# A change to a kernel

A Trainium2 kernel in Tile for eight cores. Each change is traced through the code before it is run; then its result is given, and at the end why.

## The inputs

From the reference program:

~~~python
kernel_name = 'mk_macaron_d1_jaxref_r8_7181f5'
~~~

The reference program's inputs, by name, type and shape, before any split over the cores:

~~~text
L0_attn_x: bfloat16 [8, 512, 128]
L0_attn_W_q: bfloat16 [128, 128]
L0_attn_W_k: bfloat16 [128, 128]
L0_attn_W_v: bfloat16 [128, 128]
L0_attn_W_o: bfloat16 [128, 128]
L0_ffn_ln1_g: bfloat16 [128]
L0_ffn_ln1_b: bfloat16 [128]
L0_ffn_Wqkv: bfloat16 [128, 384]
L0_ffn_bqkv: bfloat16 [384]
L0_ffn_Wo: bfloat16 [128, 128]
L0_ffn_bo: bfloat16 [128]
L0_ffn_ln2_g: bfloat16 [128]
L0_ffn_ln2_b: bfloat16 [128]
L0_ffn_gate_w: bfloat16 [128, 8]
L0_ffn_W1: bfloat16 [8, 128, 512]
L0_ffn_b1: bfloat16 [8, 512]
L0_ffn_W2: bfloat16 [8, 512, 128]
L0_ffn_b2: bfloat16 [8, 128]
L0_ffn_rW1: bfloat16 [128, 512]
L0_ffn_rb1: bfloat16 [512]
L0_ffn_rW2: bfloat16 [512, 128]
L0_ffn_rb2: bfloat16 [128]
L0_ffn_coef_w: bfloat16 [128, 2]
L0_ffn_coef_b: bfloat16 [2]
~~~

## The kernel

This version passes the check below.

~~~python
import math
import numpy as np
import concourse.bass as bass
from concourse import mybir
BF = mybir.dt.bfloat16
F32 = mybir.dt.float32
F16 = mybir.dt.float16
F32R = mybir.dt.float32r
AF = mybir.ActivationFunctionType
ALU = mybir.AluOpType
AX = mybir.AxisListType
PSUM = bass.MemoryType.PSUM
ACT = mybir.EngineType.Activation
PE = mybir.EngineType.PE
NT, H, E, EPS = 4, 16, 8, 1e-5
SCALE = 1.0 / math.sqrt(8.0)
ORDER = (8, 0, 1, 2, 3, 4, 5, 6, 7)
def input_shard_spec():
    return {"L0_attn_x": (("core_a", "core_b", "hbm"), None, None)}
def _rope_tables():
    pos = np.arange(512, dtype=np.float32)[:, None]
    fr = np.exp(-math.log(10000.0) * np.arange(0, 8, 2, dtype=np.float32) / 8).astype(np.float32)
    ang = (pos * fr).astype(np.float32)
    c, s = np.cos(ang).astype(np.float32), np.sin(ang).astype(np.float32)
    C = np.repeat(c, 2, axis=1)
    S = np.stack([-s, s], -1).reshape(512, 8)
    f = lambda a: a.reshape(128, NT, 8)
    return np.stack([f(C), f(S)], 1)
def kernel(tc, ins, outs):
    nc = tc.nc
    P = "L0_ffn_"
    V, G, A, T = nc.vector, nc.gpsimd, nc.scalar, nc.tensor
    out = outs[0]
    eye = np.eye(128, dtype=np.float32)
    rope_d = nc.inline_tensor(_rope_tables(), name="rope_tab")
    tab_d = nc.inline_tensor(np.ascontiguousarray(np.stack([eye, eye - np.float32(1 / 128)], 1)), name="eye_tab")
    def row(ap):
        return ap.rearrange("(a d) -> a d", a=1)
    def col(ap):
        return ap.rearrange("(d a) -> d a", a=1)
    with tc.tile_pool(name="cst", bufs=1) as cst, tc.tile_pool(name="wk", bufs=2) as wk, \
            tc.tile_pool(name="big", bufs=1) as big, tc.tile_pool(name="pp", bufs=8) as pp, tc.tile_pool(name="pr", bufs=8) as pr, \
            tc.tile_pool(name="ring", bufs=3, space=PSUM) as ring, tc.tile_pool(name="op", bufs=1, space=PSUM) as op, \
            tc.tile_pool(name="sd", bufs=1, space=PSUM) as sd:
        def ps(dt=F32, shape=None):
            return ring.tile(shape or [128, 2, 512], dt, name="ring")
        def ot():
            return op.tile([128, 512], F32, name="o")
        def side(dt=F32):
            return sd.tile([128, 512 if dt == F32 else 1024], dt, name="side")[:]
        xb = [cst.tile([128, 2, 128], BF, name="xb%d" % h) for h in range(2)]
        xr = ins["L0_attn_x"][0].rearrange("(p t) d -> p t d", p=128)
        for h in range(2):
            nc.sync.dma_start(xb[h][:], xr[:, 2 * h:2 * h + 2, :])
        tab = cst.tile([128, 2, 128], F32, name="tab")
        nc.scalar.dma_start(tab[:], tab_d[:])
        idf, imj = tab[:, 0, :], tab[:, 1, :]
        gbb = cst.tile([128, 4], BF, name="gbb")
        nc.scalar.dma_start(gbb[:, 0:1], col(ins[P + "ln1_g"][:]))
        nc.scalar.dma_start(gbb[:, 2:3], col(ins[P + "ln1_b"][:]))
        wqkv = cst.tile([128, 384], BF, name="wqkv")
        nc.sync.dma_start(wqkv[:], ins[P + "Wqkv"][:, :])
        bqkv = cst.tile([1, 384], BF, name="bqkv")
        nc.scalar.dma_start(bqkv[:], row(ins[P + "bqkv"][:]))
        nc.sync.dma_start(gbb[:, 1:2], col(ins[P + "ln2_g"][:]))
        nc.sync.dma_start(gbb[:, 3:4], col(ins[P + "ln2_b"][:]))
        b1r = cst.tile([128, 9, 512], BF, name="b1r")
        w1 = cst.tile([128, 9, 512], BF, name="w1")
        w2 = cst.tile([128, 9, 4, 128], BF, name="w2")
        nc.sync.dma_start(w1[:, 8, :], ins[P + "rW1"][:, :])
        for e0 in range(0, 8, 4):
            nc.sync.dma_start(w1[:, e0:e0 + 4, :], ins[P + "W1"][e0:e0 + 4].rearrange("e d f -> d e f"))
        nc.sync.dma_start(b1r[:, 8, :], row(ins[P + "rb1"][:]).to_broadcast([128, 512]))
        nc.sync.dma_start(b1r[:, 0:8, :], ins[P + "b1"][:, :].rearrange("(a e) f -> a e f", a=1).to_broadcast([128, 8, 512]))
        wo = cst.tile([128, 128], BF, name="wo")
        nc.sync.dma_start(wo[:], ins[P + "Wo"][:, :])
        bo = cst.tile([128, 128], BF, name="bo")
        G.memset(bo[:], 0.0)
        nc.sync.dma_start(bo[0:1, :], row(ins[P + "bo"][:]))
        gcw = cst.tile([128, 10], BF, name="gcw")
        nc.sync.dma_start(gcw[:, 0:8], ins[P + "gate_w"][:, :])
        nc.sync.dma_start(gcw[:, 8:10], ins[P + "coef_w"][:, :])
        gcb = cst.tile([1, 10], BF, name="gcb")
        V.memset(gcb[:], 0.0)
        nc.sync.dma_start(gcb[:, 8:10], row(ins[P + "coef_b"][:]))
        nc.sync.dma_start(w2[:, 8], ins[P + "rW2"][:, :].rearrange("(t f) d -> f t d", f=128))
        for e0 in range(0, 8, 4):
            nc.sync.dma_start(w2[:, e0:e0 + 4].rearrange("f e t d -> f (e t) d"),
                              ins[P + "W2"][e0:e0 + 4].rearrange("e (t f) d -> f (e t) d", f=128))
        b2 = cst.tile([128, 128], BF, name="b2")
        rb2 = cst.tile([128, 128], BF, name="rb2")
        G.memset(b2[:], 0.0)
        G.memset(rb2[:], 0.0)
        nc.sync.dma_start(b2[0:8, :], ins[P + "b2"][:, :])
        nc.sync.dma_start(rb2[0:1, :], row(ins[P + "rb2"][:]))
        rope = cst.tile([128, 2, NT, 8], F32, name="rope")
        nc.sync.dma_start(rope[:], rope_d[:])
        wat = cst.tile([128, 4, 128], BF, name="wat")
        for i, n in enumerate(("W_q", "W_k", "W_v", "W_o")):
            nc.sync.dma_start(wat[:, i, :], ins["L0_attn_" + n][:, :])
        mhalf = cst.tile([128, 4], F32, name="mhalf")
        V.memset(mhalf[:], -0.5)
        ohs = [cst.tile([128, 2, 128], F16, name="ohs%d" % h) for h in range(2)]
        for h in range(2):
            G.memset(ohs[h][:], 0.0)
        ones = cst.tile([128, 128], F16, name="ones")
        V.memset(ones[:], 1.0)
        onei = cst.tile([1, 128], F16, name="onei")
        V.memset(onei[:], 1.0 / 128)
        N = [[cst.tile([128, 2, H, 32], F16, name="N%d%d" % (h, t)) for t in range(2)] for h in range(2)]
        VA = [cst.tile([128, 2, H, 16], F16, name="VA%d" % h) for h in range(2)]
        VF = [cst.tile([128, 2, H, 32], F32R, name="VF%d" % h) for h in range(2)]
        for h, W in ((0, V), (1, G)):
            for t in range(2):
                W.memset(N[h][t][:, :, :, 24:32], 0.0)
                W.memset(N[h][t][:, 1, :, 24:25], 1.0)
            W.memset(VF[h][:].bitcast(F32), 0.0)
            W.memset(VF[h][:, :, 0:H:2, 8:9].bitcast(F32), 1.0)
            W.memset(VF[h][:, :, 1:H:2, 24:25].bitcast(F32), 1.0)
        onec = cst.tile([128, 1], F32, name="onec")
        V.memset(onec[:], 1.0)
        flag = cst.tile([128, 6, 32], F32, name="flag")
        def flat(a):
            return a.rearrange("p t d -> p (t d)")
        def ln_a(x, m, a, nm="bnmv"):
            mv = wk.tile([128, 2, 2], F32, name=nm)
            for t in range(2):
                st = wk.tile([128, 6], F32, name="bnst")
                V.bn_stats(st[:], x[:, t, :])
                V.bn_aggr(mv[:, t, :], st[:])
            return mv, rsq(mv, m, a, "a")
        def rsq(mv, m, a, nm):
            v = wk.tile([128, 2], F32, name="rsv" + nm)
            r = wk.tile([128, 2], F32, name="rsr" + nm)
            V.tensor_scalar(v[:], mv[:, :, 1], m, a, ALU.mult, ALU.add)
            G.tensor_tensor(r[:], v[:], mhalf[:, 0:2], op=ALU.pow)
            return r
        def x_hat(x, mv, xh):
            r = rsq(mv, 1.0, EPS, "b")
            for t in range(2):
                G.tensor_scalar(xh[:, t, :], x[:, t, :], mv[:, t, 0:1], r[:, t:t + 1], ALU.subtract, ALU.mult)
        def ln_b(x, mr):
            mv, r = mr
            y = wk.tile([128, 2, 128], F32, name="nrm")
            for t in range(2):
                V.tensor_scalar(y[:, t, :], x[:, t, :], mv[:, t, 0:1], r[:, t:t + 1], ALU.subtract, ALU.mult)
            return y
        def run(g):
            for _ in g:
                pass
        class Side:
            def __init__(self, *gens, skip=0):
                self.gens, self.skip = list(gens), skip
            def step(self):
                if self.skip:
                    self.skip -= 1
                    return None
                while self.gens:
                    try:
                        return next(self.gens[0])
                    except StopIteration:
                        self.gens.pop(0)
                return None
            def flush(self):
                while self.gens:
                    run(self.gens.pop(0))
        def hilo(y, off, tag, al=None):
            p = (al or side)()[:, 0:256]
            for t in range(2):
                last = T.transpose(p[:, 128 * t:128 * t + 128], y[:, t, :], idf)
            hi = wk.tile([128, 256], F16, name="hi" + tag)
            lo = wk.tile([128, 256], F16, name="lo" + tag)
            V.tensor_scalar(hi[:], p[:, 0:256], off, None, ALU.add)
            V.scalar_tensor_tensor(lo[:], p[:, 0:256], off, hi[:], ALU.add, ALU.subtract)
            return hi, lo, last.ins
        pool_last = []
        def build(p, h, t, ff, act, safe):
            nb = N[h][t]
            q3 = p[:, 0:256].rearrange("p (h d) -> p h d", d=8)
            v3 = p[:, 256:384].rearrange("p (h d) -> p h d", d=8)
            if not ff:
                m1 = wk.tile([128, 32, 8], F32, name="rm1")
                m2 = wk.tile([128, 32, 8], F32, name="rm2")
                tt = 2 * h + t
                V.tensor_tensor(m1[:], q3, rope[:, 0, tt:tt + 1, :].to_broadcast([128, 32, 8]), op=ALU.mult)
                s4 = q3.rearrange("p h (i two) -> p h i two", two=2)
                m4 = m2[:].rearrange("p h (i two) -> p h i two", two=2)
                r4 = rope[:, 1, tt:tt + 1, :].rearrange("p a (i two) -> p a i two", two=2)
                for z in range(2):
                    V.tensor_tensor(m4[:, :, :, z], s4[:, :, :, 1 - z], r4[:, :, :, z].to_broadcast([128, 32, 4]), op=ALU.mult)
                V.tensor_tensor(m1[:], m1[:], m2[:], op=ALU.add)
                q3 = m1[:]
            nall = nb[:].rearrange("p s h c -> p (s h) c")
            if not (act and t == 1 and ff):
                V.tensor_copy(nall[:, :, 0:8], q3)
            G.tensor_copy(nb[:, 0, :, 8:16], nb[:, 0, :, 0:8])
            pool_last.append(G.tensor_copy(nb[:, 1, :, 16:24], nb[:, 1, :, 0:8]).ins)
            if not safe:
                sq = wk.tile([128, H, 8], F32, name="sq")
                cc = wk.tile([128, H], F32, name="cc")
                V.scalar_tensor_tensor(sq[:], nb[:, 0, :, 0:8], -0.5 if ff else -0.35, nb[:, 0, :, 0:8], ALU.mult, ALU.mult)
            V.tensor_tensor(nb[:, 0, :, 16:24], q3[:, 0:16, :], nb[:, 0, :, 0:8], op=ALU.subtract)
            if not safe:
                V.tensor_reduce(cc[:], sq[:], axis=AX.X, op=ALU.add)
            V.tensor_tensor(nb[:, 1, :, 8:16], q3[:, 16:32, :], nb[:, 1, :, 0:8], op=ALU.subtract)
            if safe:
                V.memset(nb[:, 0, :, 24:25], 0.0)
            else:
                V.tensor_copy(nb[:, 0, :, 24], cc[:])
            cp = (lambda o, i: A.activation(o, i, AF.Copy)) if act else V.tensor_copy
            if ff and not safe:
                cp(VF[h][:, t, 0:H:2, 0:8], v3[:, 0:H:2, :])
                cp(VF[h][:, t, 1:H:2, 16:24], v3[:, 1:H:2, :])
            else:
                cp(VA[h][:, t, :, 0:8], v3)
        def prep(x, h, kind, xh, wts, act, r1, out, mid=None, safe=False, pm=None):
            ff = kind == "f"
            ring1 = lambda: ps()[:, 0, :]
            ring16 = lambda: ps(F16, [128, 2, 1024])[:, 0, :]
            side16 = lambda: side(F16)
            if pm is None:
                pm = (side, (side, ring1 if r1 and ff else side), (side16, ring16 if r1 else side16))
            both = pm[1][0] is not pm[1][1]
            mr = ln_a(x, 1.0 + EPS if ff else 1.0, EPS * EPS if ff else EPS, "bnmvp")
            if mid:
                yield
            y = ln_b(x, mr)
            yield
            yield
            hi, lo, last = hilo(y, 1.0 if ff else 0.0, "a", pm[0])
            yield None if ff else last
            QT = wk.tile([128, 8, 256], F16, name="QT%d" % h)
            out.append(QT)
            whi, wlo = wts
            pq = []
            for t in range(2):
                sl = slice(128 * t, 128 * t + 128)
                p = pm[1][t]()
                T.matmul(p[:, 0:384], hi[:, sl], whi, start=True, stop=False)
                last = T.matmul(p[:, 0:384], lo[:, sl], whi, start=False, stop=wlo is None)
                if wlo is not None:
                    last = T.matmul(p[:, 0:384], hi[:, sl], wlo, start=False, stop=True)
                pq.append(p)
                if t == 0 and not both:
                    build(p, h, t, ff, act, safe)
                yield last.ins if t else None
            if both:
                if act and ff:
                    A.activation(N[h][1][:].rearrange("p s h c -> p (s h) c")[:, :, 0:8], pq[1][:, 0:256].rearrange("p (h d) -> p h d", d=8), AF.Copy)
                for t in range(2):
                    build(pq[t], h, t, ff, act, safe)
            else:
                build(pq[1], h, 1, ff, act, safe)
            yield
            for t in range(2):
                sl = slice(128 * t, 128 * t + 128)
                nf = N[h][t][:].rearrange("p s h c -> p (s h c)")
                pt = pm[2][t]()
                for b in range(8):
                    last = T.transpose(pt[:, 128 * b:128 * b + 128], nf[:, 128 * b:128 * b + 128], idh[:])
                pv = pt[:].rearrange("p (b q) -> p b q", b=8)
                if act and t == 0:
                    A.activation(QT[:, :, sl], pv, AF.Copy)
                else:
                    V.tensor_copy(QT[:, :, sl], pv)
                if t and xh is not None:
                    x_hat(x, mr[0], xh)
                yield last.ins if t else None
        def s_batch(QTs, u):
            qh, g, kp = u
            s = [ps(), ps()]
            for z in range(2):
                for j in range(4):
                    js = slice(32 * j, 32 * j + 32)
                    last = T.matmul(s[j // 2][:, j % 2, 256 * z:256 * z + 256], QTs[kp][js, 4 + g, 128 * z:128 * z + 128],
                             QTs[qh][js, g, :], start=True, stop=True, skip_group_check=True)
            return s + [last.ins]
        def attend(QTs, us, side_, exp_pv, hook):
            nxt = s_batch(QTs, us[0])
            lag = []
            held = 4 if hook else 0
            def late_pv(ins):
                if ins is not None and lag:
                    with tc.issue_after(ins):
                        lag[0](0)
                        lag.pop(0)(1)
            for n, u in enumerate(us):
                s = nxt
                exps, pv = exp_pv(u)
                exps(s)
                if n + 1 < len(us) and n + 1 != held:
                    nxt = s_batch(QTs, us[n + 1])
                if n < held:
                    late_pv(side_.step())
                    late_pv(side_.step())
                else:
                    if lag:
                        lag[0](0)
                    side_.step()
                    if lag:
                        lag.pop(0)(1)
                    side_.step()
                lag.append(pv)
                if n + 1 == held:
                    while side_.gens:
                        late_pv(side_.step())
                    nxt = s_batch(QTs, us[4])
                    while lag:
                        late_pv(nxt[2])
                    side_ = hook
            lag[0](0)
            side_.step()
            lag[0](1)
            side_.flush()
        def attn_a(QTs, qh, side_, hook=None):
            Ob = ot()
            O = [Ob[:, 0:256], Ob[:, 256:512]]
            Ov = [o.rearrange("p (h c) -> p h c", c=16) for o in O]
            us = [(qh, g, kp) for kp in range(2) for g in range(4)]
            def exp_pv(u):
                _, g, kp = u
                pes = []
                def exps(s):
                    for c in range(2):
                        pe = pp.tile([128, 2, 512], F16, name="p16")
                        A.activation(pe[:], s[c][:], AF.Exp, scale=SCALE)
                        pes.append(pe)
                def pv(c):
                    for hz in range(2):
                        hd = 4 * g + 2 * c + hz
                        for z in range(2):
                            for t in range(2):
                                T.matmul(Ov[t][:, hd, 0:9], pes[c][:, hz, 256 * z + 128 * t:256 * z + 128 * t + 128],
                                         VA[kp][:, z, hd, 0:9], start=kp == 0 and hd == 0 and z == 0 and t == 0,
                                         stop=kp == 1 and z == 1, skip_group_check=True)
                return exps, pv
            attend(QTs, us, side_, exp_pv, hook)
            return O
        def attn_safe(QTs, qh):
            Ob = ot()
            O = [Ob[:, 0:256], Ob[:, 256:512]]
            for t in range(2):
                Ov = O[t].rearrange("p (h c) -> p h c", c=16)
                for h in range(H):
                    js, g = slice(32 * (h % 4), 32 * (h % 4) + 32), h // 4
                    s = ps()[:, 0, :]
                    for kp in range(2):
                        T.matmul(s[:, 256 * kp:256 * kp + 256], QTs[qh][js, g, 128 * t:128 * t + 128], QTs[kp][js, 4 + g, :],
                                 start=kp == 0, stop=True, skip_group_check=True)
                    mx = wk.tile([128, 1], F32, name="smx")
                    V.tensor_reduce(mx[:], s, axis=AX.X, op=ALU.max)
                    V.tensor_scalar(mx[:], mx[:], -SCALE, None, ALU.mult)
                    e = wk.tile([128, 512], F16, name="spe")
                    A.activation(e[:], s, AF.Exp, scale=SCALE, bias=mx[:])
                    pt = side(F16)
                    for kt in range(4):
                        T.transpose(pt[:, 128 * kt:128 * kt + 128], e[:, 128 * kt:128 * kt + 128], idh[:])
                    et = wk.tile([128, 512], F16, name="spt")
                    V.tensor_copy(et[:], pt[:, 0:512])
                    for kt in range(4):
                        T.matmul(Ov[:, h, 0:9], et[:, 128 * kt:128 * kt + 128], VA[kt // 2][:, kt % 2, h, 0:9],
                                 start=t == 0 and h == 0 and kt == 0, stop=kt == 3, skip_group_check=True)
            return O
        Os = [[big.tile([32, 2, 256], F32, name="Os%d%d" % (h, g)) for g in range(4)] for h in range(2)]
        def evac_act(o, i):
            A.activation(o, i, AF.Copy)
        def attn_f(QTs, qh, side_, hook=None):
            us = [(qh, g, kp) for kp in range(2) for g in range(4)] if qh == 0 else [(qh, g, kp) for g in range(4) for kp in range(2)]
            st = {}
            def exp_pv(u):
                _, g, kp = u
                pes = []
                def exps(s):
                    for c in range(2):
                        pe = pr.tile([128, 2, 512], F32R, name="pe")
                        A.activation(pe[:], s[c][:], AF.Exp, scale=SCALE)
                        pes.append(pe)
                def pv(c):
                    if c == 0 and (qh == 0 or kp == 0):
                        st["O"] = ot()
                    O = st["O"]
                    for z in range(2):
                        for hz in range(2):
                            T.matmul(O[0:32, 256 * c:256 * c + 256], VF[kp][:, z, 4 * g + 2 * c + hz, :], pes[c][:, hz, 256 * z:256 * z + 256],
                                     start=(qh == 0 or kp == 0) and c == 0 and z == 0 and hz == 0,
                                     stop=z == 1 and hz == 1 and (qh == 0 or kp == 1), skip_group_check=True)
                    if c == 1 and (qh == 0 or kp == 1):
                        dst = flat(Os[qh][g][:])
                        if qh == 0 and kp == 1:
                            V.tensor_tensor(dst, O[0:32, :], dst, op=ALU.add)
                        else:
                            (evac_act if hook else V.tensor_copy)(dst, O[0:32, :])
                return exps, pv
            attend(QTs, us, side_, exp_pv, hook)
        def epi_f(qh, *a):
            ob = side()
            O = [ob[:, 0:256], ob[:, 256:512]]
            for pr_ in range(8):
                for t in range(2):
                    T.transpose(O[t].rearrange("p (h c) -> p h c", c=16)[:, 2 * pr_:2 * pr_ + 2, :],
                                Os[qh][pr_ // 2][:, pr_ % 2, 128 * t:128 * t + 128], idf[0:32, 0:32])
            yield from epilogue(O, *a)
        def epilogue(O, wout, bout, resid, dst, fi):
            rc = wk.tile([128, 2, H], F32, name="rc")
            ctx = wk.tile([128, 2, 128], F16, name="ctx")
            for t in range(2):
                Ov = O[t].rearrange("p (h c) -> p h c", c=16)
                V.reciprocal(rc[:, t, :], Ov[:, :, 8])
                V.tensor_tensor(ctx[:, t, :].rearrange("p (h d) -> p h d", d=8), Ov[:, :, 0:8],
                                rc[:, t, :].rearrange("p (h a) -> p h a", a=1).to_broadcast([128, H, 8]), op=ALU.mult)
            lim = 1e30 if bout is not None else 1024.0
            fl = wk.tile([128, 32], F32, name="fl")
            rcf = rc[:].rearrange("p t h -> p (t h)")
            G.tensor_scalar(fl[:], rcf, 1e-30, None, ALU.is_ge)
            G.tensor_scalar(flag[:, fi, :], rcf, lim, None, ALU.is_le)
            G.tensor_tensor(flag[:, fi, :], flag[:, fi, :], fl[:], op=ALU.mult)
            yield
            pc = side(F16)
            ctxT = wk.tile([128, 256], F16, name="ctxT")
            for t in range(2):
                T.transpose(pc[:, 128 * t:128 * t + 128], ctx[:, t, :], idh[:])
            V.tensor_copy(ctxT[:], pc[:, 0:256])
            yield
            pw = side()
            for t in range(2):
                last = T.matmul(pw[:, 128 * t:128 * t + 128], ctxT[:, 128 * t:128 * t + 128], wout, start=True, stop=bout is None)
                if bout is not None:
                    T.matmul(pw[:, 128 * t:128 * t + 128], ones[:], bout, start=False, stop=True)
            V.tensor_tensor(flat(dst), pw[:, 0:256], flat(resid), op=ALU.add)
            yield last.ins
        def moe_pre(x1, o):
            y = ln_b(x1, ln_a(x1, 1.0, EPS))
            yield
            yield
            hi, lo, _ = hilo(y, 1.0, "m")
            o["hi"] = hi
            yield
            pl = side()
            lg = pl[:, 0:20].rearrange("p (t e) -> p t e", t=2)
            for t in range(2):
                sl = slice(128 * t, 128 * t + 128)
                T.matmul(lg[:, t, :], lo[:, sl], gw[:, 0, :], start=t == 0, stop=False, skip_group_check=True)
                T.matmul(lg[:, t, :], hi[:, sl], gw[:, 0, :], start=False, stop=False, skip_group_check=True)
                T.matmul(lg[:, t, :], hi[:, sl], gw[:, 1, :], start=False, stop=True, skip_group_check=True)
            mx = wk.tile([128, 2, 2], F32, name="mx")
            V.tensor_reduce(mx[:, :, 0], lg[:, :, 0:8], axis=AX.X, op=ALU.max)
            V.tensor_reduce(mx[:, :, 1], lg[:, :, 8:10], axis=AX.X, op=ALU.max)
            d = wk.tile([128, 2, 10], F32, name="gd")
            V.tensor_tensor(d[:, :, 0:8], lg[:, :, 0:8], mx[:, :, 0:1].to_broadcast([128, 2, 8]), op=ALU.subtract)
            oh = ohs[o["h"]]
            V.tensor_scalar(oh[:, :, 0:8], d[:, :, 0:8], 0.0, None, ALU.is_equal)
            V.tensor_tensor(d[:, :, 8:10], lg[:, :, 8:10], mx[:, :, 1:2].to_broadcast([128, 2, 2]), op=ALU.subtract)
            o["d"] = d
            yield
            pm = side(F16)
            for t in range(2):
                T.transpose(pm[:, 128 * t:128 * t + 128], oh[:, t, :], idh[:])
            ohT = wk.tile([128, 256], F16, name="ohT")
            V.tensor_copy(ohT[:], pm[:, 0:256])
            o["ohT"] = ohT
            yield
            xm = o["xm"] = []
            for k in range(4):
                pb = side()
                for z in range(2):
                    T.matmul(pb[:, 256 * z:256 * z + 256], sel[:, 2 * k + z, :], ohT[:], start=z == 0, stop=True, skip_group_check=True)
                x = wk.tile([128, 2, 256], F16, name="xm%d" % k)
                V.tensor_tensor(x[:], pb.rearrange("p (z q) -> p z q", z=2), hi[:].rearrange("p (a q) -> p a q", a=1).to_broadcast([128, 2, 256]), op=ALU.mult)
                xm += [x[:, 0, :], x[:, 1, :]]
                yield
        def moe_gate(d):
            th = wk.tile([128, 2, 10], F32, name="gth")
            A.activation(th[:], d[:], AF.Tanh, scale=0.5)
            den = wk.tile([128, 2, 10], F32, name="gden")
            V.tensor_scalar(den[:], th[:], -1.0, 1.0, ALU.mult, ALU.add)
            V.reciprocal(den[:], den[:])
            ee = wk.tile([128, 2, 10], F32, name="gee")
            V.scalar_tensor_tensor(ee[:], th[:], 1.0, den[:], ALU.add, ALU.mult)
            sm = wk.tile([128, 2, 2], F32, name="gsm")
            V.tensor_reduce(sm[:, :, 0], ee[:, :, 0:8], axis=AX.X, op=ALU.add)
            V.tensor_reduce(sm[:, :, 1], ee[:, :, 8:10], axis=AX.X, op=ALU.add)
            V.reciprocal(sm[:], sm[:])
            cf = wk.tile([128, 2, 2], F32, name="gcf")
            V.scalar_tensor_tensor(cf[:], ee[:, :, 8:10], 0.5, sm[:, :, 1:2].to_broadcast([128, 2, 2]), ALU.mult, ALU.mult)
            V.tensor_tensor(cf[:, :, 0], cf[:, :, 0], sm[:, :, 0], op=ALU.mult)
            return cf
        def moe_main(mp, x1, xin, dst, side_, late=None):
            hi = mp["hi"]
            base = wk.tile([128, 2, 128], F32, name="base")
            V.scalar_tensor_tensor(flat(base[:]), flat(x1), 0.5, flat(xin), ALU.mult, ALU.add)
            cf = mp["cf"]
            def w1s(e):
                p = ps()
                pv = p[:].rearrange("p a (b n) -> p (a b) n", b=2)
                mv = hi[:] if e == 8 else mp["xm"][e]
                for ft in range(4):
                    T.matmul(pv[:, ft, :], w1f[:, e, 128 * ft:128 * ft + 128], mv, start=ft % 2 == 0, stop=True, skip_group_check=True)
                return pv
            def w2s(i, e, hh, yp):
                for t in range(2):
                    sl = slice(128 * t, 128 * t + 128)
                    if i < 2:
                        T.matmul(yp[:, sl], ones[:] if e == 8 else mp["ohT"][:, sl], rb2[:] if e == 8 else b2[:], start=t == 0, stop=False, skip_group_check=True)
                    for ft in range(4):
                        T.matmul(yp[:, sl], hh[:, ft, sl], w2[:, e, ft, :], start=False, stop=ft == 3, skip_group_check=True)
                if e == 8:
                    for t in range(2):
                        V.scalar_tensor_tensor(base[:, t, :], yp[:, 128 * t:128 * t + 128], cf[:, t, 1:2], base[:, t, :], ALU.mult, ALU.add)
            pend = [w1s(ORDER[0]), w1s(ORDER[1])]
            lag = None
            for i, e in enumerate(ORDER):
                hh = pp.tile([128, 4, 256], F16, name="p16")
                A.activation(hh[:], pend.pop(0), AF.Gelu)
                if late and i == 7:
                    late()
                if i + 2 < 9:
                    pend.append(w1s(ORDER[i + 2]))
                side_.step()
                if lag:
                    w2s(*lag)
                side_.step()
                if i < 2:
                    ye = ot()
                lag = (i, e, hh, ye)
            w2s(*lag)
            side_.flush()
            for t in range(2):
                V.scalar_tensor_tensor(dst[:, t, :], ye[:, 128 * t:128 * t + 128], cf[:, t, 0:1], base[:, t, :], ALU.mult, ALU.add)
        def mst(i):
            M = cst.tile([128, 128], F32, name="M%d" % i)
            V.tensor_scalar(M[:], imj, gbf[:, i:i + 1], gbf[:, 2 + i:3 + i], ALU.mult, ALU.add)
            Mh = cst.tile([128, 2, 128], F16, name="Mh%d" % i)
            V.tensor_copy(Mh[:, 0, :], M[:])
            V.tensor_tensor(Mh[:, 1, :], M[:], Mh[:, 0, :], op=ALU.subtract)
            return Mh
        def fold(p, Mh, w, b, n):
            T.matmul(p, Mh[:, 0, :], w, start=True, stop=False)
            if n == 2:
                T.matmul(p, Mh[:, 1, :], w, start=False, stop=False)
            T.matmul(p, onei[:], b, start=False, stop=True)
        idh = cst.tile([128, 128], F16, name="idh")
        gbf = cst.tile([128, 4], F32, name="gbf")
        wq = cst.tile([128, 2, 384], F16, name="wq")
        w1f = cst.tile([128, 9, 512], F16, name="w1f")
        gw = cst.tile([128, 2, 10], F16, name="gw")
        idb = cst.tile([128, 128], BF, name="idb")
        watT = cst.tile([128, 512], BF, name="watT")
        sel = cst.tile([128, 8, 128], F16, name="sel")
        WF = (wq[:, 0, :], wq[:, 1, :])
        WA = (watT[:, 0:384], None)
        pair = lambda n: [big.tile([128, 2, 128], F32, name="%s%d" % (n, h)) for h in range(2)]
        mine = cst.tile([128, NT, 128], BF, name="mine")
        x1, xh, x2, x3 = pair("x1"), pair("xh"), pair("x2"), pair("x3")
        def setup_rest():
            for e in ORDER:
                q = side()
                T.matmul(q, Mh2[:, 0, :], w1[:, e, :], start=True, stop=True)
                V.scalar_tensor_tensor(w1f[:, e, :], b1r[:, e, :], 1.0 / 128, q, ALU.mult, ALU.add)
                yield
            with tc.issue_after(pool_last[3]):
                G.tensor_copy(idb[:], idf)
                G.tensor_copy(sel[:], idf[:, 0:8].rearrange("p (e a) -> p e a", a=1).to_broadcast([128, 8, 128]))
                for h in range(2):
                    G.memset(VA[h][:, :, :, 8:16], 1.0)
            pg = side()
            fold(pg[:, 0:10], Mh2, gcw[:], gcb[:], 2)
            V.tensor_copy(gw[:, 0, :], pg[:, 0:10])
            V.tensor_tensor(gw[:, 1, :], pg[:, 0:10], gw[:, 0, :], op=ALU.subtract)
            yield
            pw = side(F16).bitcast(BF)
            for i in range(4):
                T.transpose(pw[:, 128 * i:128 * i + 128], wat[:, i, :], idb[:])
            V.tensor_copy(watT[:], pw[:, 0:512])
            yield
        with tc.manual_schedule(engines={ACT, PE, mybir.EngineType.DVE}):
            QT = []
            rq = []
            def q1(h):
                if not rq:
                    rq.append(ps())
                return rq[0][:, h, :]
            o32 = lambda: ot()[:]
            o16 = lambda: op.tile([128, 1024], F16, name="o")[:]
            ring16 = lambda: ps(F16, [128, 2, 1024])[:, 0, :]
            side16 = lambda: side(F16)
            g0 = prep(xb[0][:], 0, "f", xh[0][:], WF, True, True, QT, mid=True, pm=(side, (side, lambda: q1(0)), (side16, ring16)))
            g1 = prep(xb[1][:], 1, "f", xh[1][:], WF, False, True, QT, mid=True, pm=(o32, (o32, lambda: q1(1)), (side16, o16)))
            next(g0)
            V.tensor_copy(gbf[:, 0:1], gbb[:, 0:1])
            V.tensor_scalar(gbf[:, 2:3], gbb[:, 2:3], 1.0 / 128, None, ALU.mult)
            Mh1 = mst(0)
            V.tensor_copy(idh[:], idf)
            next(g1)
            pq = ps()[:, 0, :]
            fold(pq[:, 0:384], Mh1, wqkv[:], bqkv[:], 2)
            A.activation(wq[:, 0, :], pq[:, 0:384], AF.Copy)
            next(g0)
            next(g1)
            V.tensor_tensor(wq[:, 1, :], pq[:, 0:384], wq[:, 0, :], op=ALU.subtract)
            next(g0)
            next(g0)
            next(g1)
            next(g1)
            next(g0)
            next(g0)
            next(g1)
            next(g1)
            next(g0)
            next(g0)
            next(g0)
            run(g0)
            V.tensor_copy(gbf[:, 1:2], gbb[:, 1:2])
            V.tensor_scalar(gbf[:, 3:4], gbb[:, 3:4], 1.0 / 128, None, ALU.mult)
            Mh2 = mst(1)
        with tc.manual_schedule(engines={ACT}):
            none = Side()
            for L in range(2):
                xin = (xb, x3)[L]
                dst = ([x2[0][:], x2[1][:]], [mine[:, 0:2, :], mine[:, 2:4, :]])[L]
                if L == 0:
                    sd0 = Side(g1, setup_rest())
                    sd1 = None
                else:
                    sd0 = Side(epilogue(O1, watT[:, 384:512], None, x2[1][:], x3[1][:], 3),
                               prep(x3[1][:], 1, "f", xh[1][:], WF, False, True, QT))
                    sd1 = Side()
                attn_f(QT, 0, sd0, sd1)
                mp0, mp1 = {"h": 0}, {"h": 1}
                attn_f(QT, 1, Side(epi_f(0, wo[:], bo[:], xh[0][:], x1[0][:], 4 * L), moe_pre(x1[0][:], mp0)))
                mp0["cf"] = moe_gate(mp0["d"])
                def late():
                    mp1["cf"] = moe_gate(mp1["d"])
                moe_main(mp0, x1[0][:], xin[0][:], dst[0],
                         Side(epi_f(1, wo[:], bo[:], xh[1][:], x1[1][:], 4 * L + 1), moe_pre(x1[1][:], mp1)), late)
                if L == 0:
                    QA = []
                    moe_main(mp1, x1[1][:], xin[1][:], dst[1], Side(prep(x2[0][:], 0, "a", None, WA, False, False, QA), skip=4))
                    O0 = attn_a(QA, 0, Side(prep(x2[1][:], 1, "a", None, WA, False, True, QA), skip=3), none)
                    QT = []
                    O1 = attn_a(QA, 1, Side(epilogue(O0, watT[:, 384:512], None, x2[0][:], x3[0][:], 2),
                                            prep(x3[0][:], 0, "f", xh[0][:], WF, False, False, QT)))
                else:
                    cnt = wk.tile([1, 1], mybir.dt.int32, name="cnt")
                    def count():
                        fm = wk.tile([128, 1], F32, name="fm")
                        V.tensor_reduce(fm[:], flag[:].rearrange("p a b -> p (a b)"), axis=AX.X, op=ALU.min)
                        fp = side()
                        T.matmul(fp[0:1, 0:1], fm[:], onec[:], start=True, stop=True)
                        V.tensor_copy(cnt[:], fp[0:1, 0:1])
                        yield
                    res = wk.tile([128, 2, 128], BF, name="res")
                    moe_main(mp1, x1[1][:], xin[1][:], res[:], Side(count(), skip=8))
                    rv = nc.values_load(cnt[0:1, 0:1], min_val=0, max_val=128)
        with tc.If(rv >= 128) as arm:
            V.tensor_copy(mine[:, 2:4, :], res[:])
        with arm.Else():
            xs = xb
            for L in range(3):
                ff = L != 1
                QT = []
                for h in range(2):
                    run(prep(xs[h][:], h, "f" if ff else "a", xh[h][:] if ff else None, WF if ff else WA, False, False, QT, safe=True))
                for h in range(2):
                    O = attn_safe(QT, h)
                    if ff:
                        run(epilogue(O, wo[:], bo[:], xh[h][:], x1[h][:], h))
                    else:
                        run(epilogue(O, watT[:, 384:512], None, xs[h][:], x3[h][:], h))
                if ff:
                    for h in range(2):
                        mp = {"h": h}
                        run(moe_pre(x1[h][:], mp))
                        mp["cf"] = moe_gate(mp["d"])
                        moe_main(mp, x1[h][:], xs[h][:], x2[h][:] if L == 0 else mine[:, 2 * h:2 * h + 2, :], Side())
                xs = (x2, x3, None)[L]
        every = cst.tile([128, 8, 512], BF, name="every")
        with tc.collective(replica_groups=[list(range(8))], shared_outs=[every[:]], sems=1) as cc:
            (recv,) = cc.sems
            cc.remote_dma_broadcast_einops(every[:], mine[:].rearrange("p t d -> p (t d)"), remote_sem=recv, repeat="R p f -> S p R f")
            cc.wait_inc(recv, 16, acquire=[every[:]])
        ov = out.rearrange("r (p t) d -> p r (t d)", p=128)
        for q, eng in enumerate((nc.sync, nc.scalar)):
            eng.dma_start(ov[:, 4 * q:4 * q + 4, :], every[:, 4 * q:4 * q + 4, :])
~~~

## The check

Each version is built for the chip and then run in the instruction-level simulator with its race detector on. The run must end, and the outputs must be finite and agree with the reference within bounds. A version can fail by a data race, a semaphore race, a deadlock, NaN or inf, wrong values, a read of memory that it has not written, or a refusal by the build. The simulator fills memory that was never written with NaN and refuses most reads of bytes that still belong to an earlier tile. Tile gives a tile its slot at its first write; tiles of one tag take their slots in the order in which the code first writes them, while other ready work may be reordered; a deadlock over slots is found when the kernel is built.

## Change 1, to the kernel above

~~~diff
--- before.py
+++ after.py
@@ -53,11 +53,11 @@
         for h in range(2):
             nc.sync.dma_start(xb[h][:], xr[:, 2 * h:2 * h + 2, :])
         tab = cst.tile([128, 2, 128], F32, name="tab")
-        nc.scalar.dma_start(tab[:], tab_d[:])
         idf, imj = tab[:, 0, :], tab[:, 1, :]
         gbb = cst.tile([128, 4], BF, name="gbb")
         nc.scalar.dma_start(gbb[:, 0:1], col(ins[P + "ln1_g"][:]))
-        nc.scalar.dma_start(gbb[:, 2:3], col(ins[P + "ln1_b"][:]))
+        nc.gpsimd.dma_start(gbb[:, 2:3], col(ins[P + "ln1_b"][:]))
+        nc.scalar.dma_start(tab[:], tab_d[:])
         wqkv = cst.tile([128, 384], BF, name="wqkv")
         nc.sync.dma_start(wqkv[:], ins[P + "Wqkv"][:, :])
         bqkv = cst.tile([1, 384], BF, name="bqkv")
@@ -484,15 +484,15 @@
             V.scalar_tensor_tensor(cf[:], ee[:, :, 8:10], 0.5, sm[:, :, 1:2].to_broadcast([128, 2, 2]), ALU.mult, ALU.mult)
             V.tensor_tensor(cf[:, :, 0], cf[:, :, 0], sm[:, :, 0], op=ALU.mult)
             return cf
-        def moe_main(mp, x1, xin, dst, side_, late=None):
+        def moe_main(mp, x1, xin, dst, side_, late=None, after=None):
             hi = mp["hi"]
             base = wk.tile([128, 2, 128], F32, name="base")
             V.scalar_tensor_tensor(flat(base[:]), flat(x1), 0.5, flat(xin), ALU.mult, ALU.add)
             cf = mp["cf"]
-            def w1s(e):
+            def w1s(e, mp=mp):
                 p = ps()
                 pv = p[:].rearrange("p a (b n) -> p (a b) n", b=2)
-                mv = hi[:] if e == 8 else mp["xm"][e]
+                mv = mp["hi"][:] if e == 8 else mp["xm"][e]
                 for ft in range(4):
                     T.matmul(pv[:, ft, :], w1f[:, e, 128 * ft:128 * ft + 128], mv, start=ft % 2 == 0, stop=True, skip_group_check=True)
                 return pv
@@ -506,7 +506,7 @@
                 if e == 8:
                     for t in range(2):
                         V.scalar_tensor_tensor(base[:, t, :], yp[:, 128 * t:128 * t + 128], cf[:, t, 1:2], base[:, t, :], ALU.mult, ALU.add)
-            pend = [w1s(ORDER[0]), w1s(ORDER[1])]
+            pend = [mp.get("w1") or w1s(ORDER[0]), w1s(ORDER[1])]
             lag = None
             for i, e in enumerate(ORDER):
                 hh = pp.tile([128, 4, 256], F16, name="p16")
@@ -515,6 +515,8 @@
                     late()
                 if i + 2 < 9:
                     pend.append(w1s(ORDER[i + 2]))
+                elif after and i == 7:
+                    after["w1"] = w1s(ORDER[0], after)
                 side_.step()
                 if lag:
                     w2s(*lag)
@@ -574,38 +576,28 @@
             yield
         with tc.manual_schedule(engines={ACT, PE, mybir.EngineType.DVE}):
             QT = []
-            rq = []
-            def q1(h):
-                if not rq:
-                    rq.append(ps())
-                return rq[0][:, h, :]
-            o32 = lambda: ot()[:]
-            o16 = lambda: op.tile([128, 1024], F16, name="o")[:]
-            ring16 = lambda: ps(F16, [128, 2, 1024])[:, 0, :]
             side16 = lambda: side(F16)
-            g0 = prep(xb[0][:], 0, "f", xh[0][:], WF, True, True, QT, mid=True, pm=(side, (side, lambda: q1(0)), (side16, ring16)))
-            g1 = prep(xb[1][:], 1, "f", xh[1][:], WF, False, True, QT, mid=True, pm=(o32, (o32, lambda: q1(1)), (side16, o16)))
-            next(g0)
+            g0 = prep(xb[0][:], 0, "f", xh[0][:], WF, True, True, QT, mid=True)
+            g1 = prep(xb[1][:], 1, "f", xh[1][:], WF, False, False, QT, mid=True, pm=(lambda: ot()[:], (side, side), (side16, side16)))
+            next(g0)
+            next(g1)
             V.tensor_copy(gbf[:, 0:1], gbb[:, 0:1])
             V.tensor_scalar(gbf[:, 2:3], gbb[:, 2:3], 1.0 / 128, None, ALU.mult)
             Mh1 = mst(0)
             V.tensor_copy(idh[:], idf)
-            next(g1)
             pq = ps()[:, 0, :]
             fold(pq[:, 0:384], Mh1, wqkv[:], bqkv[:], 2)
             A.activation(wq[:, 0, :], pq[:, 0:384], AF.Copy)
             next(g0)
+            next(g0)
+            next(g0)
+            V.tensor_tensor(wq[:, 1, :], pq[:, 0:384], wq[:, 0, :], op=ALU.subtract)
             next(g1)
-            V.tensor_tensor(wq[:, 1, :], pq[:, 0:384], wq[:, 0, :], op=ALU.subtract)
+            next(g0)
             next(g0)
             next(g0)
             next(g1)
             next(g1)
-            next(g0)
-            next(g0)
-            next(g1)
-            next(g1)
-            next(g0)
             next(g0)
             next(g0)
             run(g0)
@@ -631,7 +623,7 @@
                 def late():
                     mp1["cf"] = moe_gate(mp1["d"])
                 moe_main(mp0, x1[0][:], xin[0][:], dst[0],
-                         Side(epi_f(1, wo[:], bo[:], xh[1][:], x1[1][:], 4 * L + 1), moe_pre(x1[1][:], mp1)), late)
+                         Side(epi_f(1, wo[:], bo[:], xh[1][:], x1[1][:], 4 * L + 1), moe_pre(x1[1][:], mp1)), late, mp1)
                 if L == 0:
                     QA = []
                     moe_main(mp1, x1[1][:], xin[1][:], dst[1], Side(prep(x2[0][:], 0, "a", None, WA, False, False, QA), skip=4))
~~~

### Trace

1. Hunks in order.
   - Loads: the `tab` DMA moves after `gbb[:, 0:1]` on the ACT queue. `gbb[:, 2:3]` moves to the GpSimd queue.
   - `moe_main` gains `after`. `w1s` takes `mp` and reads `mp["hi"]`. `pend` may start from `mp.get("w1")`. At `i == 7`, `after["w1"] = w1s(ORDER[0], after)` takes one more `ring` tile.
   - Prologue: `q1`, `o32`, `o16` and `ring16` go. `g0` uses `prep`'s default `pm`. `g1` uses `ot` for `hilo` and `side` for the rest. The `next` order changes, touching tags `side`, `ring`, `o`, `nrm`, `hia`, `loa` and `bnmvp`.
   - The call for `mp0` passes `mp1` as `after`.

2. Loads. `gbb[:, 2:3]` is a BF-to-BF copy into a [128,1] SBUF column, with no transpose, which the Trainium skill's DMA page allows from GpSimd. The four `gbb` DMAs name disjoint columns. Readers of columns 0 and 2 are `V.tensor_copy(gbf[:, 0:1], ...)` and `V.tensor_scalar(gbf[:, 2:3], ...)`, whose waits Tile generates from the accesses. `tab` is still written before `imj` in `mst(0)` and `idf` in `hilo` read it. These moves close.

3. How far does each generator go? With `mid=True` the yields of `prep` are: 1 statistics, 2 `ln_b`, 3 bare, 4 `hilo`, 5 first projection, 6 second projection, 7 build, 8 first transpose, 9 second transpose. The new order is g0:1, g1:1, then the fold and `wq[:, 0]`, g0:2, 3, 4, `wq[:, 1]`, g1:2, g0:5, 6, 7, g1:3, 4, g0:8, 9, `run(g0)`. So `g0` finishes and `g1` stops after its `hilo`. Before, `g1` had reached 6.

4. Are both `wq` halves written before use? `wq[:, 0, :]` comes from ACT before g0:2, and `wq[:, 1, :]` from VectorE after g0:4. The first `T.matmul(p[:, 0:384], hi[:, sl], whi...)` is in g0:5. Both writes precede it, as does `Mh1`, which feeds the fold. `idh` is written before g0:8 reads it.

5. Can the manually ordered ACT, PE and DVE streams form a slot cycle? `side` has one slot. g0:4 writes it and `hi`/`lo` read it on DVE in the same step. g0:5 takes it next. `both` is true for `g0` (`side` is not `ring1`), so this tile is held until `build(pq[0])` in g0:7. Between, g0:6 takes `ring1`, not `side`. g1:4 comes after g0:7 and uses `ot`. g0:8 takes `side` after the builds. No intervening step needs the held bank.

6. `ring` has three two-bank slots. In the prologue they go to `pq`, `ring1` at g0:6 and `ring16` at g0:9, exactly three. `pq` is last read by the `wq[:, 1, :]` subtraction, before g0:5. `ring1` is read by the ACT copy, the ACT `VF` copies and the DVE build, all in g0:7. Attention's first two `ps()` calls reuse those after their readers. Total PSUM stays 6 + 1 + 1 banks.

7. Two-buffer SBUF tags: `nrm`, `hia`, `loa`, `bnmvp` and `rsra` each get one g0 and one g1 tile, filling two slots. g1:1 now runs before `mst(0)`, but its second slot leaves g0's `r` intact. g0:9's `x_hat` reads g0's `mr[0]`, also intact.

8. Does attention read `QT[1]` before it exists? At entry only g0 has run `out.append(QT)`, so the list has one element. For L=0, `attn_f(QT, 0, sd0, None)` has `held = 0` and units ordered kp=0, g=0..3, then kp=1. `s_batch` for unit 0 and, at n=0, 1, 2, for units 1, 2, 3 index only `QTs[0]`. At n=3 `s_batch(us[4])` indexes `QTs[1]`. By then n=0, 1, 2 have made two `side_.step()` calls each, six in all. They run g1:5, 6, 7, 8, 9 and then the first `setup_rest` step. The append occurs on the first step and both column halves are written by the fifth. The margin is one step.

9. Other g1 products. `VF[1]` is first read by unit 4's `pv`, emitted at n=5, while g1's builds run in step 1 (t=0) and step 3 (t=1). `pool_last[3]` is appended in g1:7, before `setup_rest` reaches its `issue_after`, because Side drains g1 first. The steps number 5 + 11 = 16, and `flush` takes any left.

10. Is there a circular wait with ACT in manual order? g1 has `act=False`, so its projections, builds and transposes use PE, DVE and Pool only. Unit 4's exponentials wait on QT1 without g1 waiting on a later ACT instruction. In `side`, g1:5 builds t=0 in the same step before g1:6 claims the slot, since `both` is false. The `o` slot used by g1:4 is read in that step, before the first `pv` calls `ot()`.

11. The early expert matmul: is `mp1["hi"]` present at i=7? Seven iterations have made 14 steps. `epi_f` uses three. Step 4 passes its end and reaches `moe_pre`'s first yield, step 5 the second, and step 6 stores `o["hi"]`. `late()` likewise needs `d`, stored at step 7. Both exist. `ORDER[0]` is 8, so `w1s` reads `mp["hi"]`, not `xm`, and its default binding keeps ordinary calls on their own `mp`.

12. Ring slots there: expert index 6 used slot a, 7 slot b and 8 slot c. At i=7 the Gelu of 7 is already emitted, and the extra tile takes a, whose Gelu was at i=6. No further `ps()` occurs in that call, as the side work uses `side`. Then `moe_main(mp1)` pops the held tile first, and `w1s(ORDER[1])` takes b, freed by Gelu 7. At its i=0 `w1s(ORDER[2])` takes c, freed by Gelu 8. ACT's order agrees with the slot order, so this closes too.

13. Does `him` survive? It has two slots: mp0 and mp1 of one layer. The next layer's mp0 reuses the first only after its readers. For L=1 the dictionaries are fresh, so no stale `w1` is picked up. The safe arm passes no `after`, and `get` gives None there. `mp.get("w1") or ...` asks the truth of an access pattern. The printed lines do not define that, and nothing shows it raising or false. If it were false, the tile would merely be recomputed.

14. Forecast: no fault follows from the traced lines. The riskiest new access is `QTs[1]` in `s_batch(us[4])`. It is closed by the six `side_.step()` calls before n=3, against the five that g1 needs. The values are the same arithmetic reordered, so a pass is expected, with a small remainder for builder behaviour outside the printed lines.

Verdict before the run: it passes the check (chance of passing: 90 in 100).

### Result

The version passed the check.

## Why change 1 passed

A near version read memory that it had not written, or went out of bounds:

~~~text
concourse.bass_interp.WorkerFailure: Worker process crashed during simulation: 1 (exit code 1), 2 (exit code 1), 3 (exit code 1), 4 (exit code 1), 5 (exit code 1), 6 (exit code 1), 7 (exit code 1), 8 (exit code 1)
Worker 1 raised RuntimeError: Attempt to read data for sbuf tensor QT1_398 (id: 94) accessed memory that's uninitialized
(The other workers' errors are in this exception's `raised`, and on stderr.)
~~~

From that version to this one:

~~~diff
--- before.py
+++ after.py
@@ -493,5 +493,5 @@
                 p = ps()
                 pv = p[:].rearrange("p a (b n) -> p (a b) n", b=2)
-                mv = hi[:] if e == 8 else mp["xm"][e]
+                mv = mp["hi"][:] if e == 8 else mp["xm"][e]
                 for ft in range(4):
                     T.matmul(pv[:, ft, :], w1f[:, e, 128 * ft:128 * ft + 128], mv, start=ft % 2 == 0, stop=True, skip_group_check=True)
@@ -577,6 +577,7 @@
         with tc.manual_schedule(engines={ACT, PE, mybir.EngineType.DVE}):
             QT = []
+            side16 = lambda: side(F16)
             g0 = prep(xb[0][:], 0, "f", xh[0][:], WF, True, True, QT, mid=True)
-            g1 = prep(xb[1][:], 1, "f", xh[1][:], WF, False, False, QT, mid=True)
+            g1 = prep(xb[1][:], 1, "f", xh[1][:], WF, False, False, QT, mid=True, pm=(lambda: ot()[:], (side, side), (side16, side16)))
             next(g0)
             next(g1)
@@ -592,8 +593,13 @@
             next(g0)
             V.tensor_tensor(wq[:, 1, :], pq[:, 0:384], wq[:, 0, :], op=ALU.subtract)
-            for _ in range(5):
-                next(g0)
+            next(g1)
+            next(g0)
+            next(g0)
+            next(g0)
+            next(g1)
+            next(g1)
+            next(g0)
+            next(g0)
             run(g0)
-            next(g1)
             V.tensor_copy(gbf[:, 1:2], gbb[:, 1:2])
             V.tensor_scalar(gbf[:, 3:4], gbb[:, 3:4], 1.0 / 128, None, ALU.mult)
~~~

The place most easily broken is the first use of the second half's `QT`. In the first `attn_f` call of layer 0, `held` is 0, so `s_batch` for `us[4]`, the first unit with kp=1, is issued at n=3, after only six `side_.step()` calls. `QTs[1]` must be fully written by then in program order.

`prep` with `mid=True` has nine yields. This version advances `g1` four times in the prologue: one `next(g1)` after the first `next(g0)`, one after the `wq[:, 1, :]` subtraction and two before the last `g0` steps. Yields 5 to 9 remain, so the fifth step writes the second half of `QT[1]` and the sixth is spare.

The near version has one `next(g1)` near the start and one after `run(g0)`. Seven yields remain, but only six steps come before the read. The sixth ends at yield 8, the t=0 transposes, so columns 128 to 255 are still unwritten. That matches the message "sbuf tensor QT1_398 ... accessed memory that's uninitialized". The rule is the code's step count together with the checker's message on unwritten memory. Giving `g1` its own `hilo` bank, `lambda: ot()[:]`, keeps the earlier `hilo` out of the single `side` slot.

On a chip. No chip run of this version is shown, and a pass in the simulator leaves that open.

The trace in hindsight. The forecast was right. Step 8 decided it, with step 3's count: six steps before the read, five needed. The near run supports that margin, since seven needed against six failed on `QT1`.
Step 13 rested on unknown behaviour of `mp.get("w1") or ...`; the pass shows that it does not raise, though not which operand was taken. Its `him` count holds: one tile per `moe_pre`, two slots.
Step 9's sixteen steps recount: five for `g1`, then nine experts and two more yields of `setup_rest`.
Step 6's reuse of `pq` and `ring1` by the first attention tiles holds.

To carry over. When a software-pipelined generator's prologue is rearranged, count its remaining yields against the side steps issued before the first read of its output in program order.
